# A change to a kernel

A Trainium2 kernel in raw Bass. Each change is traced through the code before it is run; then its result is given, and at the end why.

## The inputs

The reference program's inputs, by name, type and shape:

~~~text
x: float32 [32, 64, 256]
ctx_1024: float32 [32, 64, 128]
fside_BxSx2_0: float32 [32, 64, 2]
L0_xattn_Wq: float32 [256, 256]
L0_xattn_Wkv: float32 [128, 512]
L0_xattn_Wout: float32 [256, 256]
L0_xattn_bout: float32 [256]
L0_ffn_gamma: float32 [256]
L0_ffn_beta: float32 [256]
L0_ffn_mu: float32 [256, 16, 128]
L0_ffn_scale: float32 [1]
L0_ffn_W1: float32 [16, 256, 64]
L0_ffn_b1: float32 [16, 64]
L0_ffn_W2: float32 [16, 64, 256]
L0_ffn_b2: float32 [16, 256]
~~~

## The kernel

This version passes the check below. Parts that the changes do not touch are left out, as marked.

~~~python
import concourse.bass as bass
from concourse import mybir
from contextlib import ExitStack
F32 = mybir.dt.float32
F32R = mybir.dt.float32r
ALU = mybir.AluOpType
ACT = mybir.ActivationFunctionType
AX = mybir.AxisListType
P = 128
BATCH, SEQ, DIM, CDIM = 32, 64, 256, 128
TILES = BATCH * SEQ // P
KD = DIM // P
HEADS, HD = 32, 8
EXPERTS, SLOTS, HID = 16, 128, 64
ES = EXPERTS * SLOTS
AHEAD = 4
BANK = 512
LN_EPS = 1e-5
L2_EPS = 1e-12
ROPE_FREQ = (1.0, 0.01)
SAFE = 80.0
GROUPS = 4
HC = HID + 1
def wait(eng, sem, value):
    if isinstance(value, int) and value <= 0:
        return
    eng.wait_ge(sem, value)
def build(nc, x, ctx_in, pos, Wq, Wkv, Wout, bout, gamma, beta, mu, scale, W1, b1, W2, b2, out):
    ctx = ExitStack()
    with ctx:
        def sb(name, *shape, dt=F32):
            return ctx.enter_context(nc.sbuf_tensor(name, list(shape), dt))
        def split(name, *shape):
            return sb(name + "_h", *shape, dt=F32R), sb(name + "_l", *shape, dt=F32R)
        def sem(name):
            return ctx.enter_context(nc.semaphore(name))
        ident = sb("ident", P, P)
        ones = sb("ones", P, P)
        wqkv = split("wqkv", P, KD + 2, DIM)
        wo = sb("wo", P, KD, DIM)
# ... lines 41 to 58 left out
        xa = sb("xa", P, TILES, DIM)
        ctile = sb("ctile", P, 2, CDIM)
# ... lines 61 to 63 left out
        xn = sb("xn", P, 2, DIM)
        xT = split("xT", P, 3, P)
# ... lines 66 to 76 left out
        oT = sb("oT", P, DIM)
        st2 = sb("st2", P, TILES, 6)
        ln2 = sb("ln2", P, 8, TILES)
# ... lines 80 to 82 left out
        xlT = split("xlT", P, KD, P)
        eb = sb("eb", P, EXPERTS, SLOTS)
# ... lines 85 to 89 left out
        bank = [ctx.enter_context(nc.psum_tensor(f"bank{i}", [P, BANK], F32)) for i in range(8)]
# ... lines 91 to 116 left out
        w12_ready = sem("w12_ready")
        mu_ready = sem("mu_ready")
# ... lines 119 to 130 left out
        xT_filled = sem("xT_filled")
        xT_split = sem("xT_split")
# ... lines 133 to 137 left out
        v_ready = sem("v_ready")
# ... lines 139 to 145 left out
        pT_ready = sem("pT_ready")
# ... lines 147 to 150 left out
        x1_ready = sem("x1_ready")
        st2_ready = sem("st2_ready")
        var_step = sem("var_step")
        var_ready = sem("var_ready")
        r2_step = sem("r2_step")
        r2_ready = sem("r2_ready")
# ... lines 157 to 167 left out
        e_ready = sem("e_ready")
# ... lines 169 to 178 left out
        hn_ready = sem("hn_ready")
# ... lines 180 to 192 left out
        out_d = out.rearrange("b s d -> (b s) d").rearrange("(t p) d -> p t d", p=P)
        def row(v, n):
            return v.rearrange("(a d) -> a d", a=1).broadcast_to([P, n])
        PER = BANK // (2 * HC)
        HG = [range(i, min(i + PER, EXPERTS)) for i in range(0, EXPERTS, PER)]
        GG = [(HG[i][0], HG[min(i + 1, len(HG) - 1)][-1] + 1) for i in range(0, len(HG), 2)]
        HB = (4, 5, 3)
        def flat(t):
            return t[:].rearrange("p a b -> p (a b)")
        wqkv_raw = flat(pT)[:, 0:(KD + 2) * DIM].rearrange("p (k n) -> p k n", n=DIM)
        w1_raw, w2_raw = w12_raw[:, 0, :], w12_raw[:, 1, :]
        musq = [flat(eb), w12_raw[:, 0, :]]
        diag = w12_raw[:, 1, :].rearrange("p (e s) -> p e s", s=P)
# ... lines 206 to 211 left out
        XW = EXPERTS * 2 * HC
# ... lines 213 to 220 left out
            def load_ctx(t, p):
                wait(sp, xT_filled, t - 1)
                sp.dma_start(ctile[:, p, :], ctx_d[:, t, :]).then_inc(ctx_loaded[p], 16)
            def store(t, p):
                sp.wait_ge(yo_ready, t + 1)
                sp.dma_start(out_d[:, t, :], yo[:, p, :]).then_inc(stored[p], 16)
# ... lines 227 to 261 left out
        def _(pool):
# ... lines 263 to 283 left out
            def norm_x(t, p):
                g.tensor_tensor(xc[:, p, :], xa[:, t, :], ln1[:, 4, t].unsqueeze(1).broadcast_to([P, DIM]),
                                ALU.subtract).then_inc(xc_done, 1)
                pool.wait_ge(xc_done, t + 1)
                wait(pool, xT_filled, t - 1)
                g.tensor_tensor(xn[:, p, :], xc[:, p, :], ln1[:, 6, t].unsqueeze(1).broadcast_to([P, DIM]),
                                ALU.mult).then_inc(xn_ready, 1)
                g.tensor_tensor(xa[:, t, :], xa[:, t, :], boutb[:], ALU.add).then_inc(xb_ready, 1)
            def deviations(L, t0, t1, step, base, done):
                rsqrt(L[:, 5, t0:t1], L[:, 6, t0:t1], (L[:, 1, t0:t1], L[:, 3, t0:t1], L[:, 7, t0:t1]), step, base)\
                    .then_inc(done, 1)
            def split_pool(raw, halves, base, done):
                high, low = halves
                g.tensor_copy(high, raw).then_inc(split_step, 1)
                pool.wait_ge(split_step, base + 1)
                g.tensor_tensor(low, raw, high.bitcast(F32), ALU.subtract).then_inc(done, 1)
# ... lines 300 to 309 left out
            R = [mu_r[:, i, :] for i in range(5)]
# ... lines 311 to 330 left out
            split_pool(w2_raw, [flat(h) for h in w2], 3, w12_ready)
            pool.wait_ge(w12_ready, 2)
            g.memset(w12f[:, 0:XW], 0.0).then_inc(xw_step, 1)
            pool.wait_ge(xw_step, 1)
            for b in range(2):
                g.memset(xw[64 * b:64 * b + 64, :, b * HC + HID:b * HC + HC], 1.0).then_inc(xw_const, 1)
            pool.wait_ge(xw_const, 2)
            with pool.Fori(6, TILES // 2) as i:
                for p in range(2):
                    norm_x(i * 2 + p, p)
            pool.wait_ge(var_ready, 1)
            deviations(ln2, 0, TILES - 2, r2_step, 0, r2_ready)
            def affine(t, p):
                pool.wait_ge(z_ready, t + 1)
                g.tensor_tensor(xl[:, p, :], xl[:, p, :], gammab, ALU.mult).then_inc(aff_step, 1)
                pool.wait_ge(aff_step, t + 1)
                g.tensor_tensor(xl[:, p, :], xl[:, p, :], betab, ALU.add).then_inc(xl_ready, 1)
            def row_scale(t, p):
                s = sm2[:, p, :]
                pool.wait_ge(ss_clamped, t + 1)
                rsqrt(s[:, 0:1], s[:, 3:4], (s[:, 1:2], s[:, 2:3], s[:, 4:5]), rn_step, t * 6).then_inc(rn_step, 1)
                pool.wait_ge(rn_step, t * 6 + 6)
                wait(pool, e_ready, (t - 1) * 4)
                g.tensor_tensor(rn[:, p:p + 1], s[:, 3:4], scaleb[:], ALU.mult).then_inc(rn_ready, 1)
            pool.wait_ge(wb_loaded, 64)
            affine(0, 0)
            row_scale(0, 0)
            affine(1, 1)
            for t in range(2):
                row_scale(t + 1, 1 - t)
                affine(t + 2, t)
                if t == 0:
                    pool.wait_ge(var_ready, 2)
                    deviations(ln2, TILES - 2, TILES, r2_step, 5, r2_ready)
            with pool.Fori(1, TILES // 2 - 1) as i:
                for p in range(2):
                    row_scale(i * 2 + p + 1, 1 - p)
                    affine(i * 2 + p + 2, p)
            row_scale(TILES - 1, 1)
        @block.scalar
        def _(act):
# ... lines 372 to 374 left out
            act.wait_ge(wqkv_loaded, 32)
            a.copy(flat(wqkv[0]), flat(wqkv_raw)).then_inc(wqkv_step, 1)
            def exp_group(t, p, gr):
                act.wait_ge(sub_done, t * 4 + gr + 1)
                a.activation(pb[:, p, gr], pb[:, p, gr], ACT.Exp, scale=HD ** -0.5).then_inc(p_ready, 1)
            def pT_copy(t, gr):
                act.wait_ge(pT_filled, t * 4 + gr + 1)
                a.copy(pT[:, 4 * gr:4 * gr + 4, :].rearrange("p a b -> p (a b)"), bank[6 + gr % 2][:])\
                    .then_inc(pT_ready, 1)
            def v_copy(t, p):
                act.wait_ge(v_filled, t + 1)
                wait(act, o_filled, t - 1)
                for b in range(2):
                    for j in range(2):
                        src = bank[5][64 * b:64 * b + 64, 0:DIM].rearrange(
                            "p (m r j d) -> p r m j d", m=8, r=2, j=2)[:, :, :, j, :]
                        dst = vb[64 * j:64 * j + 64, p, b, :, 0:256].rearrange(
                            "p r (m c) -> p r m c", c=32)[:, :, :, 8 * j:8 * j + 8]
                        a.copy(dst, src).then_inc(v_ready, 1)
            def kq_copy(t):
                for half in range(2):
                    act.wait_ge(kq_filled, t * 3 + half + 1)
                    a.copy(kT[:, half], bank[half][:].rearrange("p (j n) -> p j n", j=4)).then_inc(kq_ready, 1)
                act.wait_ge(kq_filled, t * 3 + 3)
                a.copy(qT[:], bank[2][:, 0:DIM].rearrange("p (j n) -> p j n", j=2)).then_inc(kq_ready, 1)
            def step(s, p, before=True, after=True):
                for gr in (0, 1):
                    exp_group(s, p, gr)
                if before:
                    for gr in range(GROUPS):
                        pT_copy(s - 1, gr)
                for gr in (2, 3):
                    exp_group(s, p, gr)
                if after:
                    v_copy(s + 1, 1 - p)
                    kq_copy(s + 1)
            act.wait_ge(consts_dve, 5)
            v_copy(0, 0)
            kq_copy(0)
            step(0, 0, before=False)
            act.wait_ge(mu_loaded, 16)
            for k in range(KD):
                a.activation(musq[k], mu_raw[:, k, :], ACT.Square).then_inc(musq_ready, 1)
            step(1, 1)
            with act.Fori(1, 3) as i:
# ... lines 420 to 423 left out
                a.copy(mu_rb[:, c * BANK:(c + 1) * BANK], bank[6 + c % 2][:]).then_inc(rb_ready, 1)
            with act.Fori(3, TILES // 2 - 1) as i:
                for p in range(2):
                    step(i * 2 + p, p)
            step(TILES - 2, 0)
            step(TILES - 1, 1, after=False)
            for gr in range(GROUPS):
                pT_copy(TILES - 1, gr)
            def sumsq(t, p):
                act.wait_ge(xl_ready, t + 1)
                a.activation(sq, xl[:, p, :], ACT.Square, accum_out=ss[:, p:p + 1]).then_inc(ss_ready, 1)
            def slot_exps(t, p):
                act.wait_ge(rn_ready, t + 1)
                wait(act, es_ready, t)
                for c in range(4):
                    act.wait_ge(l_filled, t * 4 + c + 1)
                    a.activation(eb[:, 4 * c:4 * c + 4, :].rearrange("p a b -> p (a b)"), bank[c % 2][:], ACT.Exp,
                                 scale=rn[:, p:p + 1], bias=nshift[:]).then_inc(e_ready, 1)
            def eT_copy(t):
                for gr in (0, 2):
                    act.wait_ge(eT_filled, t * 4 + gr + 1)
                    a.copy(eT[:, 4 * gr:4 * gr + 4, :].rearrange("p a b -> p (a b)"),
                           bank[(6, 7, 0, 1)[gr]][:]).then_inc(eT_act, 1)
            def gelus(t):
                for i, (e0, e1) in enumerate(GG):
                    act.wait_ge(hn_ready, t * len(HG) + min(2 * i + 2, len(HG)))
                    a.activation(hb[:, e0:e1], hb[:, e0:e1], ACT.Gelu).then_inc(h_ready, 1)
            def gT_high(t):
                for c in range(2):
                    act.wait_ge(g_filled, t * 2 + c + 1)
                    a.copy(gT[0][:, 4 * c:4 * c + 4, :].rearrange("p a b -> p (a b)"), bank[(3, 6)[c]][:])\
                        .then_inc(gT_split, 1)
            def ffn_step(s, p, last=False, sums=True):
                eT_copy(s)
                gelus(s)
                if not last:
                    slot_exps(s + 1, 1 - p)
                gT_high(s)
                if sums:
                    sumsq(s + 2, p)
            act.wait_ge(shift_ready, 1)
            act.wait_ge(w12_ready, 2)
            sumsq(0, 0)
            slot_exps(0, 0)
            sumsq(1, 1)
            with act.Fori(0, TILES // 2 - 1) as i:
                for p in range(2):
                    ffn_step(i * 2 + p, p)
            ffn_step(TILES - 2, 0, sums=False)
            ffn_step(TILES - 1, 1, last=True, sums=False)
        @block.vector
        def _(dve):
# ... lines 476 to 485 left out
            def moments(st, L, t0, t1, var_scale, var_bias, step, base, done):
                L = [L[:, i, t0:t1] for i in range(8)]
                st = [st[:, t0:t1, i] for i in range(6)]
                v.tensor_tensor(L[0], st[1], st[4], ALU.add).then_inc(step, 1)
                v.tensor_tensor(L[1], st[1], st[4], ALU.subtract).then_inc(step, 1)
                v.tensor_tensor(L[2], st[2], st[5], ALU.add).then_inc(step, 1)
                dve.wait_ge(step, base + 3)
                v.tensor_scalar(L[4], L[0], 0.5, None, ALU.mult).then_inc(step, 1)
                v.tensor_tensor(L[3], L[1], L[1], ALU.mult).then_inc(step, 1)
                dve.wait_ge(step, base + 5)
                v.tensor_scalar(L[3], L[3], DIM / 4.0, None, ALU.mult).then_inc(step, 1)
                dve.wait_ge(step, base + 6)
                v.tensor_tensor(L[2], L[2], L[3], ALU.add).then_inc(step, 1)
                dve.wait_ge(step, base + 7)
                v.tensor_scalar(L[5], L[2], var_scale / DIM, var_bias, ALU.mult, ALU.add).then_inc(done, 1)
# ... lines 501 to 505 left out
            PI = 3.141592653589793
            PI32 = 3.1415925
            TURN_HI, ROUND = 6.28125, 12582912.0
            TURN_LO = 2 * PI - TURN_HI
# ... lines 510 to 514 left out
            dve.wait_ge(ang_step, 3)
            v.tensor_scalar(turns[:], ang[:], 1 / (2 * PI), ROUND, ALU.mult, ALU.add).then_inc(ang_step, 1)
            dve.wait_ge(ang_step, 4)
            v.tensor_scalar(turns[:], turns[:], ROUND, None, ALU.subtract).then_inc(ang_step, 1)
            dve.wait_ge(ang_step, 5)
            af, tf = (z[:].rearrange("p a t c f -> p (a t c f)") for z in (ang, turns))
# ... lines 521 to 523 left out
            v.scalar_tensor_tensor(out=af, in0=tf, scalar=-TURN_LO, in1=af, op0=ALU.mult, op1=ALU.add)\
                .then_inc(ang_step, 1)
            dve.wait_ge(ang_step, 7)
            v.tensor_scalar(af, af, PI32, -PI32, ALU.min, ALU.max).then_inc(ang_ready, 1)
            def xT_copy(t):
                dve.wait_ge(xT_filled, t + 1)
                v.tensor_copy(flat(xT[0]), bank[5][:, 0:3 * P]).then_inc(xT_split, 1)
                dve.wait_ge(xT_split, t + 1)
                v.tensor_tensor(flat(xT[1]), bank[5][:, 0:3 * P], flat(xT[0]).bitcast(F32), ALU.subtract)\
                    .then_inc(xT_ready, 1)
            def rope_products(t):
                dve.wait_ge(qk_filled, t + 1)
                src = bank[4][:].rearrange("p (h c) -> p h c", c=8)
                v.tensor_tensor(ra[:], src, cosb[:, t, :].unsqueeze(1).broadcast_to([P, 64, 8]), ALU.mult)\
                    .then_inc(ropeab_done, 1)
                v.tensor_tensor(rb[:], src, sinb[:, t, :].unsqueeze(1).broadcast_to([P, 64, 8]), ALU.mult)\
                    .then_inc(ropeab_done, 1)
            def rope_sums(t):
                dve.wait_ge(ropeab_done, t * 2 + 2)
                for e in range(2):
                    v.tensor_tensor(qr[:].rearrange("p (n e) -> p n e", e=2)[:, :, e],
                                    ra[:, 0:32].rearrange("p h (c e) -> p (h c) e", e=2)[:, :, e],
                                    rb[:, 0:32].rearrange("p h (c e) -> p (h c) e", e=2)[:, :, 1 - e],
                                    ALU.add).then_inc(qk_roped, 1)
                    for half in range(2):
                        dst = kz[:, half].rearrange("p (j r) -> p j r", j=4)[:, :, 0:128].rearrange(
                            "p j (g q) -> p j g q", q=32)[:, :, :, 0:8].rearrange(
                            "p j g (c e) -> p j g c e", e=2)[:, :, :, :, e]
                        ka, kb = (z[:, 32 + 16 * half:48 + 16 * half].rearrange(
                            "p (g j) (c e) -> p j g c e", j=4, e=2) for z in (ra, rb))
                        v.tensor_tensor(dst, ka[:, :, :, :, e], kb[:, :, :, :, 1 - e], ALU.add)\
                            .then_inc(qk_roped, 1)
            def softmax_max(t, gr):
                dve.wait_ge(s_filled, t * 4 + gr + 1)
                v.reduce_max(mx[:, gr, :], bank[gr][:].rearrange("p (h k) -> p h k", k=SEQ), AX.X)\
                    .then_inc(max_done, 1)
            def softmax_sub(t, p, gr):
                dve.wait_ge(max_done, t * 4 + gr + 1)
                v.tensor_tensor(pb[:, p, gr], bank[gr][:].rearrange("p (h k) -> p h k", k=SEQ),
                                mx[:, gr, :].unsqueeze(2).broadcast_to([P, 8, SEQ]), ALU.subtract)\
                    .then_inc(sub_done, 1)
            def softmax(t, p, g0):
                for gr in (g0, g0 + 1):
                    softmax_max(t, gr)
                for gr in (g0, g0 + 1):
                    softmax_sub(t, p, gr)
            def normalise(t):
                dve.wait_ge(o_filled, t + 1)
                v.reciprocal(rc[:], bank[4][:, DIM:2 * DIM]).then_inc(rc_done, 1)
                dve.wait_ge(rc_done, t + 1)
                v.tensor_tensor(oT[:], bank[4][:, 0:DIM], rc[:], ALU.mult).then_inc(oT_ready, 1)
            def residual(t):
                dve.wait_ge(a_filled, t + 1)
                dve.wait_ge(xb_ready, t + 1)
                v.tensor_tensor(xa[:, t, :], bank[6][:, 0:DIM], xa[:, t, :], ALU.add).then_inc(x1_ready, 1)
                dve.wait_ge(x1_ready, t + 1)
                v.bn_stats(st2[:, t, :], xa[:, t, :]).then_inc(st2_ready, 1)
            def step(s, p, before=True, after=True, out=True):
                if after:
                    xT_copy(s + 1)
                if out:
                    residual(s - 2)
                softmax(s, p, 0)
                if after:
                    rope_products(s + 1)
                softmax(s, p, 2)
                if after:
                    rope_sums(s + 1)
                if before:
                    normalise(s - 1)
            dve.wait_ge(wqkv_step, 1)
            v.tensor_tensor(flat(wqkv[1]), flat(wqkv_raw), flat(wqkv[0]).bitcast(F32), ALU.subtract)\
                .then_inc(wqkv_ready, 1)
            xT_copy(0)
            dve.wait_ge(sin_ready, 1)
# ... lines 599 to 612 left out
            dve.wait_ge(shift_step, 2)
            v.tensor_scalar(nshift[:], nshift[:], SAFE, 0.0, ALU.add, ALU.min).then_inc(shift_ready, 1)
            step(0, 0, before=False, out=False)
            step(1, 1, out=False)
            dve.wait_ge(x_loaded[1], 16)
            with dve.Fori(AHEAD // 4, TILES // 4) as i:
                for u in range(4):
                    v.bn_stats(st1[:, i * 4 + u, :], xa[:, i * 4 + u, :]).then_inc(st1_ready, 1)
            dve.wait_ge(st1_ready, TILES)
            moments(st1, ln1, AHEAD, TILES, 1.0, LN_EPS, var1_step, 7, var1_ready)
            dve.wait_ge(muss_ready, 1)
            v.tensor_scalar(mu_r[:, 0, :], bank[6][:, 0:EXPERTS], L2_EPS * L2_EPS, None, ALU.max)\
                .then_inc(muss_clamped, 1)
            with dve.Fori(1, TILES // 2 - 1) as i:
                for p in range(2):
                    step(i * 2 + p, p)
            step(TILES - 2, 0)
            step(TILES - 1, 1, after=False)
            dve.wait_ge(st2_ready, TILES - 2)
            moments(st2, ln2, 0, TILES - 2, 1 + LN_EPS, LN_EPS * LN_EPS, var_step, 0, var_ready)
            def center(t, p):
                wait(dve, xlT_filled, t - 1)
                v.tensor_scalar(xl[:, p, :], xa[:, t, :], ln2[:, 4, t].unsqueeze(1), ln2[:, 6, t].unsqueeze(1),
                                ALU.subtract, ALU.mult).then_inc(z_ready, 1)
            def clamp(t, p):
                dve.wait_ge(ss_ready, t + 1)
                wait(dve, rn_ready, t - 1)
                v.tensor_scalar(sm2[:, p, 0:1], ss[:, p:p + 1], L2_EPS * L2_EPS, None, ALU.max)\
                    .then_inc(ss_clamped, 1)
            def xlT_copy(t):
                dve.wait_ge(xlT_filled, t + 1)
                v.tensor_copy(flat(xlT[0]), bank[2][:, 0:DIM]).then_inc(xlT_split, 1)
                dve.wait_ge(xlT_split, t + 1)
                v.tensor_tensor(flat(xlT[1]), bank[2][:, 0:DIM], flat(xlT[0]).bitcast(F32), ALU.subtract)\
                    .then_inc(xlT_ready, 1)
            def xw_copy(t):
                for c in range(2):
                    dve.wait_ge(xw_filled, t * 2 + c + 1)
                    for b in range(2):
                        rows = slice(64 * b, 64 * b + 64)
                        v.tensor_tensor(xw[rows, 8 * c:8 * c + 8, b * HC:b * HC + HID],
                                        bank[2 + c][rows].rearrange("p (e h) -> p e h", h=HID),
                                        b1b[rows, 8 * c:8 * c + 8, :], ALU.add).then_inc(xw_ready, 1)
            def eT_copy(t, gr):
                dve.wait_ge(eT_filled, t * 4 + gr + 1)
                v.tensor_copy(eT[:, 4 * gr:4 * gr + 4, :].rearrange("p a b -> p (a b)"), bank[(6, 7, 0, 1)[gr]][:])\
                    .then_inc(eT_dve, 1)
            def sums(t, p):
                wait(dve, esT_filled, t)
                dve.wait_ge(e_ready, t * 4 + 4)
                v.reduce_sum(es[:], eb[:], AX.X).then_inc(es_ready, 1)
                dve.wait_ge(es_ready, t + 1)
                v.reduce_sum(rs[:, p, 0:1], es[:], AX.X).then_inc(rs_step, 1)
                dve.wait_ge(rs_step, t * 2 + 1)
                v.reciprocal(rs[:, p, 1:2], rs[:, p, 0:1]).then_inc(rs_step, 1)
            def hidden(t):
                for i, gr in enumerate(HG):
                    n, e0 = len(gr), gr[0]
                    dve.wait_ge(h_filled, t * len(HG) + i + 1)
                    src = bank[HB[i % 3]][:, 0:n * 2 * HC].rearrange("p (n b c) -> p n b c", b=2, c=HC)
                    v.reciprocal(rh[:, e0:e0 + n, :], src[:, :, :, HID]).then_inc(rh_done, 1)
                    dve.wait_ge(rh_done, t * len(HG) + i + 1)
                    v.tensor_tensor(hb[:, e0:e0 + n], src[:, :, :, 0:HID],
                                    rh[:, e0:e0 + n, :].unsqueeze(3).broadcast_to([P, n, 2, HID]),
                                    ALU.mult).then_inc(hn_ready, 1)
            def gT_low(t):
                dve.wait_ge(esT_filled, t + 1)
                v.tensor_copy(esT[:], bank[7][0:EXPERTS, 0:P]).then_inc(esT_ready, 1)
                for c in range(2):
                    high, low = (h[:, 4 * c:4 * c + 4, :].rearrange("p a b -> p (a b)") for h in gT)
                    dve.wait_ge(gT_split, t * 2 + c + 1)
                    v.tensor_tensor(low, bank[(3, 6)[c]][:], high.bitcast(F32), ALU.subtract).then_inc(gT_ready, 1)
            def finish(t, p):
                dve.wait_ge(y_filled, t + 1)
                dve.wait_ge(rs_step, t * 2 + 2)
                if not isinstance(t, int) or t >= 2:
                    dve.wait_ge(stored[p], (t - p) * 8)
                v.scalar_tensor_tensor(out=yo[:, p, :], in0=bank[4][:, 0:DIM], scalar=rs[:, p, 1:2], in1=xa[:, t, :],
                                       op0=ALU.mult, op1=ALU.add).then_inc(yo_ready, 1)
            def ffn_step(s, p, last=False, ahead=True):
                if not last:
                    clamp(s + 1, 1 - p)
                xw_copy(s)
                if not last:
                    xlT_copy(s + 1)
                eT_copy(s, 3)
                eT_copy(s, 1)
                hidden(s)
                if ahead:
                    center(s + 2, p)
                gT_low(s)
                if not last:
                    sums(s + 1, 1 - p)
                finish(s, p)
            residual(TILES - 2)
            dve.wait_ge(r2_ready, 1)
            center(0, 0)
            center(1, 1)
            normalise(TILES - 1)
            clamp(0, 0)
            xlT_copy(0)
            residual(TILES - 1)
            dve.wait_ge(st2_ready, TILES)
            moments(st2, ln2, TILES - 2, TILES, 1 + LN_EPS, LN_EPS * LN_EPS, var_step, 7, var_ready)
            dve.wait_ge(wb_loaded, 64)
            dve.wait_ge(xw_const, 2)
            sums(0, 0)
            ffn_step(0, 0)
            ffn_step(1, 1)
            dve.wait_ge(r2_ready, 2)
            with dve.Fori(1, TILES // 2 - 1) as i:
                for p in range(2):
                    ffn_step(i * 2 + p, p)
            ffn_step(TILES - 2, 0, ahead=False)
            ffn_step(TILES - 1, 1, last=True, ahead=False)
        @block.tensor
        def _(pe):
            mm = nc.tensor.matmul
            pe.wait_ge(consts_pool, 4)
            def mm3(o, a, b, first=True, last=True):
                mm(o, a[1], b[0], start=first, stop=False)
                mm(o, a[0], b[1], start=False, stop=False)
                return mm(o, a[0], b[0], start=False, stop=last)
            def transpose_x(t, p):
                pe.wait_ge(xn_ready, t + 1)
                pe.wait_ge(ctx_loaded[p], (t - p) * 8 + 16)
                wait(pe, v_ready, t * 4)
                for k in range(KD):
                    nc.tensor.transpose(bank[5][:, k * P:(k + 1) * P], xn[:, p, k * P:(k + 1) * P], ident[:])
                nc.tensor.transpose(bank[5][:, 2 * P:3 * P], ctile[:, p, :], ident[:]).then_inc(xT_filled, 1)
            def project_qk(t):
                pe.wait_ge(xT_ready, t + 1)
                wait(pe, oT_ready, t - 2)
                for k in range(KD):
                    mm3(bank[4][:, 0:DIM], [h[:, k, :] for h in xT], [h[:, k, :] for h in wqkv],
                        first=(k == 0), last=(k == KD - 1))
                mm3(bank[4][:, DIM:2 * DIM], [h[:, KD, :] for h in xT], [h[:, KD, :] for h in wqkv])\
                    .then_inc(qk_filled, 1)
            def project_v(t):
                mm3(bank[5][:, 0:DIM], [h[:, KD, :] for h in xT], [h[:, KD + 1, :] for h in wqkv])\
                    .then_inc(v_filled, 1)
            def transpose_kq(t):
                pe.wait_ge(qk_roped, t * 6 + 6)
                wait(pe, sub_done, t * 4)
                for half in range(2):
                    for j in range(4):
                        m = nc.tensor.transpose(bank[half][:, j * P:(j + 1) * P], kz[:, half, j * P:(j + 1) * P],
                                                ident[:])
                    m.then_inc(kq_filled, 1)
                for k in range(KD):
                    m = nc.tensor.transpose(bank[2][:, k * P:(k + 1) * P], qr[:, k * P:(k + 1) * P], ident[:])
                m.then_inc(kq_filled, 1)
            def logits(t):
                pe.wait_ge(kq_ready, t * 3 + 3)
                wait(pe, sub_done, t * 4)
                for g0 in (0, 2):
                    for half in range(2):
                        for b in range(2):
                            for g in (g0, g0 + 1):
                                rows, cols = slice(32 * g, 32 * g + 32), slice(64 * b, 64 * b + 64)
                                m = mm(bank[g][cols, 256 * half:256 * half + 256].rearrange("p (j n) -> p j n", j=4),
                                       qT[rows, half, cols], kT[rows, half, :, cols], start=True, stop=True)
                                if half and b:
                                    m.then_inc(s_filled, 1)
            def transpose_p(t, p):
                for gr in range(GROUPS):
                    pe.wait_ge(p_ready, t * 4 + gr + 1)
                    if gr == 0:
                        wait(pe, x1_ready, t)
                    if gr >= 2:
                        pe.wait_ge(pT_ready, t * 4 + gr - 1)
                    for i in range(4):
                        m = nc.tensor.transpose(bank[6 + gr % 2][:, i * P:(i + 1) * P],
                                                pb[:, p, gr, 2 * i:2 * i + 2, :].rearrange("p h k -> p (h k)"),
                                                ident[:])
                    m.then_inc(pT_filled, 1)
            def attend(t, p, roped=True):
                pe.wait_ge(pT_ready, t * 4 + 4)
                pe.wait_ge(v_ready, t * 4 + 4)
                if roped:
                    pe.wait_ge(ropeab_done, t * 2 + 6)
                else:
                    pe.wait_ge(oT_ready, t)
                for half in range(2):
                    for b in range(2):
                        for what in range(2):
                            for r in range(2):
                                for g in range(GROUPS):
                                    m_ = half * GROUPS + g
                                    c = 256 * r + 32 * m_
                                    lhs = hone[:, r, :] if what else \
                                        vb[:, p, b].rearrange("p r c -> p (r c)")[:, c:c + 32]
                                    c = what * DIM + half * P + b * 64
                                    m = mm(bank[4][32 * g:32 * g + 32, c:c + 64], lhs,
                                           pT[:, 4 * g + 2 * half + r, b * 64:b * 64 + 64],
                                           start=(r == 0), stop=(r == 1))
                m.then_inc(o_filled, 1)
            def project_out(t):
                pe.wait_ge(oT_ready, t + 1)
                for k in range(KD):
                    m = mm(bank[6][:, 0:DIM], oT[:, k * P:(k + 1) * P], wo[:, k, :], start=(k == 0), stop=(k == KD - 1))
                m.then_inc(a_filled, 1)
            def step(s, p, before=True, after=True, out=True):
                if after:
                    transpose_x(s + 1, 1 - p)
                if out:
                    project_out(s - 2)
                logits(s)
                if after:
                    project_qk(s + 1)
                if before:
                    transpose_p(s - 1, 1 - p)
                if after:
                    project_v(s + 1)
                if before:
                    attend(s - 1, 1 - p, roped=after)
                if after:
                    transpose_kq(s + 1)
            transpose_x(0, 0)
            pe.wait_ge(wqkv_ready, 1)
            project_qk(0)
            project_v(0)
            transpose_kq(0)
            step(0, 0, before=False, out=False)
            step(1, 1, out=False)
            pe.wait_ge(musq_ready, 2)
            for e in range(EXPERTS):
                for k in range(KD):
                    m = mm(bank[6][:, e:e + 1], musq[k][:, e * SLOTS:(e + 1) * SLOTS], ones[:, 0:1],
                           start=(k == 0), stop=(k == KD - 1))
            m.then_inc(muss_ready, 1)
            pe.wait_ge(muss_clamped, 1)
            pe.wait_ge(wo_loaded, 16)
            with pe.Fori(1, 3) as i:
                for p in range(2):
                    step(i * 2 + p, p)
            pe.wait_ge(diag_ready, 1)
            for c in range(4):
                if c >= 2:
                    pe.wait_ge(rb_ready, c - 1)
                mm(bank[6 + c % 2][:], ones[:], diag[:, 4 * c:4 * c + 4, :].rearrange("p e s -> p (e s)"),
                   start=True, stop=True).then_inc(rb_filled, 1)
            pe.wait_ge(rb_ready, 4)
            with pe.Fori(3, TILES // 2 - 1) as i:
                for p in range(2):
                    step(i * 2 + p, p)
            step(TILES - 2, 0)
            step(TILES - 1, 1, after=False)
            project_out(TILES - 2)
            transpose_p(TILES - 1, 1)
            attend(TILES - 1, 1, roped=False)
            def transpose_xl(t, p):
                pe.wait_ge(xl_ready, t + 1)
                wait(pe, xw_ready, t * 4 - 2)
                for k in range(KD):
                    m = nc.tensor.transpose(bank[2][:, k * P:(k + 1) * P], xl[:, p, k * P:(k + 1) * P], ident[:])
                m.then_inc(xlT_filled, 1)
            def slot_logits(t):
                pe.wait_ge(xlT_ready, t + 1)
                for c in range(4):
                    if c < 2:
                        wait(pe, (eT_act, eT_dve)[c], (t * 2, t * 2 - 1)[c])
                    else:
                        pe.wait_ge(e_ready, t * 4 + c - 1)
                    for k in range(KD):
                        m = mm3(bank[c % 2][:], [h[:, k, :] for h in xlT],
                                [h[:, k, c * BANK:(c + 1) * BANK] for h in mun], first=(k == 0), last=(k == KD - 1))
                    m.then_inc(l_filled, 1)
            def expand(t):
                for c in range(2):
                    for k in range(KD):
                        m = mm3(bank[2 + c][:], [h[:, k, :] for h in xlT],
                                [h[:, k, c * BANK:(c + 1) * BANK] for h in w1], first=(k == 0), last=(k == KD - 1))
                    m.then_inc(xw_filled, 1)
            def transpose_e(t):
                for gr in range(4):
                    pe.wait_ge(e_ready, t * 4 + gr + 1)
                    for i in range(4):
                        m = nc.tensor.transpose(bank[(6, 7, 0, 1)[gr]][:, i * P:(i + 1) * P], eb[:, 4 * gr + i, :],
                                                ident[:])
                    m.then_inc(eT_filled, 1)
            def dispatch(t):
                pe.wait_ge(xw_ready, t * 4 + 4)
                for i, gr in enumerate(HG):
                    if i == 0:
                        wait(pe, yo_ready, t)
                    if i >= 3:
                        pe.wait_ge(hn_ready, t * len(HG) + i - 2)
                    for n, e in enumerate(gr):
                        m = mm(bank[HB[i % 3]][:, n * 2 * HC:(n + 1) * 2 * HC], eb[:, e, :], xw[:, e, :],
                               start=True, stop=True)
                    m.then_inc(h_filled, 1)
            def combine(t):
                pe.wait_ge(es_ready, t + 1)
                pe.wait_ge(eT_act, t * 2 + 2)
                pe.wait_ge(eT_dve, t * 2 + 2)
                nc.tensor.transpose(bank[7][0:EXPERTS, 0:P], es[:], ident[:]).then_inc(esT_filled, 1)
                pe.wait_ge(h_ready, t * len(GG) + len(GG))
                for c in range(2):
                    for i in range(4):
                        for b in range(2):
                            for r in range(2):
                                e = 8 * c + 2 * i + r
                                m = mm((bank[3], bank[6])[c][64 * r:64 * r + 64, i * P + b * 64:i * P + b * 64 + 64],
                                       hb[:, e, b, :], eT[:, e, b * 64:b * 64 + 64], start=True, stop=True)
                    m.then_inc(g_filled, 1)
            def contract(t):
                pe.wait_ge(esT_ready, t + 1)
                mm(bank[4][:, 0:DIM], esT[:], b2s[:], start=True, stop=False)
                for i in range(EXPERTS // 2):
                    pe.wait_ge(gT_ready, t * 2 + i // 4 + 1)
                    m = mm3(bank[4][:, 0:DIM], [h[:, i, :] for h in gT], [h[:, i, :] for h in w2],
                            first=False, last=(i == EXPERTS // 2 - 1))
                m.then_inc(y_filled, 1)
            def ffn_step(s, p, last=False):
                expand(s)
                transpose_e(s)
                if not last:
                    transpose_xl(s + 1, 1 - p)
                dispatch(s)
                if not last:
                    slot_logits(s + 1)
                combine(s)
                contract(s)
            pe.wait_ge(wb_loaded, 64)
            pe.wait_ge(sub_done, TILES * 4)
            transpose_xl(0, 0)
            pe.wait_ge(mu_ready, 2)
            slot_logits(0)
            project_out(TILES - 1)
            pe.wait_ge(w12_ready, 2)
            pe.wait_ge(x1_ready, TILES)
            ffn_step(0, 0)
            ffn_step(1, 1)
            with pe.Fori(1, TILES // 2 - 1) as i:
                for p in range(2):
                    ffn_step(i * 2 + p, p)
            ffn_step(TILES - 2, 0)
            ffn_step(TILES - 1, 1, last=True)
_INS = ['x', 'ctx_1024', 'fside_BxSx2_0', 'L0_xattn_Wq', 'L0_xattn_Wkv', 'L0_xattn_Wout', 'L0_xattn_bout',
        'L0_ffn_gamma', 'L0_ffn_beta', 'L0_ffn_mu', 'L0_ffn_scale', 'L0_ffn_W1', 'L0_ffn_b1', 'L0_ffn_W2',
        'L0_ffn_b2']
def kernel(**inputs):
# ... lines 956 to 961 left out
    for name in _INS:
        a = _np.ascontiguousarray(inputs[name])
        arrays[f"in_{name}"] = a
        args.append(nc.dram_tensor(f"in_{name}", a.shape, _mybir.dt.from_np(a.dtype), kind="ExternalInput").ap())
    out = nc.dram_tensor("out", (BATCH, SEQ, DIM), F32, kind="ExternalOutput").ap()
# ... lines 967 to 970 left out
~~~

## The check

Each version is built for the chip and then run in the instruction-level simulator with its race detector on. The run must end, and the outputs must be finite and agree with the reference within bounds. A version can fail by a data race, a semaphore race, a deadlock, NaN or inf, wrong values, a read of memory that it has not written, or a refusal by the build. The simulator fills memory that was never written with NaN and refuses most reads of bytes that still belong to an earlier tile. The race detector takes semaphore waits and drains, with what follows from them, as order. Queue order serves between TensorE's matmuls and transposes, except in the row-tile case below; on another engine it does not order a compute instruction's write after an earlier compute instruction's read, whatever the distance. It also counts as data races, when nothing orders them, two engines on one PSUM bank and 32-partition quadrant, reads included; two matmuls from different row tiles of one tiling mode into one bank and quadrant; and two Pool instructions in which different Q7 cores both read or both write the same 16 partitions, the cores being counted from each operand's start partition. A wait on an engine's compute instruction covers its earlier compute instructions. Most reads of SBUF or PSUM bytes last written under another tensor's name are refused, padding included.

## Change 1, to the kernel above

~~~diff
--- before.py
+++ after.py
@@ -196,6 +196,7 @@
         PER = BANK // (2 * HC)
         HG = [range(i, min(i + PER, EXPERTS)) for i in range(0, EXPERTS, PER)]
         GG = [(HG[i][0], HG[min(i + 1, len(HG) - 1)][-1] + 1) for i in range(0, len(HG), 2)]
+        LB = (0, 1, 2, 5)
         HB = (4, 5, 3)
         def flat(t):
             return t[:].rearrange("p a b -> p (a b)")
@@ -339,7 +340,7 @@
                 for p in range(2):
                     norm_x(i * 2 + p, p)
             pool.wait_ge(var_ready, 1)
-            deviations(ln2, 0, TILES - 2, r2_step, 0, r2_ready)
+            deviations(ln2, 0, TILES - 4, r2_step, 0, r2_ready)
             def affine(t, p):
                 pool.wait_ge(z_ready, t + 1)
                 g.tensor_tensor(xl[:, p, :], xl[:, p, :], gammab, ALU.mult).then_inc(aff_step, 1)
@@ -361,7 +362,7 @@
                 affine(t + 2, t)
                 if t == 0:
                     pool.wait_ge(var_ready, 2)
-                    deviations(ln2, TILES - 2, TILES, r2_step, 5, r2_ready)
+                    deviations(ln2, TILES - 4, TILES, r2_step, 5, r2_ready)
             with pool.Fori(1, TILES // 2 - 1) as i:
                 for p in range(2):
                     row_scale(i * 2 + p + 1, 1 - p)
@@ -386,7 +387,7 @@
                 wait(act, o_filled, t - 1)
                 for b in range(2):
                     for j in range(2):
-                        src = bank[5][64 * b:64 * b + 64, 0:DIM].rearrange(
+                        src = bank[6][64 * b:64 * b + 64, 0:DIM].rearrange(
                             "p (m r j d) -> p r m j d", m=8, r=2, j=2)[:, :, :, j, :]
                         dst = vb[64 * j:64 * j + 64, p, b, :, 0:256].rearrange(
                             "p r (m c) -> p r m c", c=32)[:, :, :, 8 * j:8 * j + 8]
@@ -406,11 +407,11 @@
                 for gr in (2, 3):
                     exp_group(s, p, gr)
                 if after:
+                    kq_copy(s + 1)
                     v_copy(s + 1, 1 - p)
-                    kq_copy(s + 1)
             act.wait_ge(consts_dve, 5)
+            kq_copy(0)
             v_copy(0, 0)
-            kq_copy(0)
             step(0, 0, before=False)
             act.wait_ge(mu_loaded, 16)
             for k in range(KD):
@@ -427,8 +428,6 @@
                     step(i * 2 + p, p)
             step(TILES - 2, 0)
             step(TILES - 1, 1, after=False)
-            for gr in range(GROUPS):
-                pT_copy(TILES - 1, gr)
             def sumsq(t, p):
                 act.wait_ge(xl_ready, t + 1)
                 a.activation(sq, xl[:, p, :], ACT.Square, accum_out=ss[:, p:p + 1]).then_inc(ss_ready, 1)
@@ -437,7 +436,7 @@
                 wait(act, es_ready, t)
                 for c in range(4):
                     act.wait_ge(l_filled, t * 4 + c + 1)
-                    a.activation(eb[:, 4 * c:4 * c + 4, :].rearrange("p a b -> p (a b)"), bank[c % 2][:], ACT.Exp,
+                    a.activation(eb[:, 4 * c:4 * c + 4, :].rearrange("p a b -> p (a b)"), bank[LB[c]][:], ACT.Exp,
                                  scale=rn[:, p:p + 1], bias=nshift[:]).then_inc(e_ready, 1)
             def eT_copy(t):
                 for gr in (0, 2):
@@ -465,6 +464,8 @@
             act.wait_ge(w12_ready, 2)
             sumsq(0, 0)
             slot_exps(0, 0)
+            for gr in range(GROUPS):
+                pT_copy(TILES - 1, gr)
             sumsq(1, 1)
             with act.Fori(0, TILES // 2 - 1) as i:
                 for p in range(2):
@@ -527,9 +528,9 @@
             v.tensor_scalar(af, af, PI32, -PI32, ALU.min, ALU.max).then_inc(ang_ready, 1)
             def xT_copy(t):
                 dve.wait_ge(xT_filled, t + 1)
-                v.tensor_copy(flat(xT[0]), bank[5][:, 0:3 * P]).then_inc(xT_split, 1)
+                v.tensor_copy(flat(xT[0]), bank[7][:, 0:3 * P]).then_inc(xT_split, 1)
                 dve.wait_ge(xT_split, t + 1)
-                v.tensor_tensor(flat(xT[1]), bank[5][:, 0:3 * P], flat(xT[0]).bitcast(F32), ALU.subtract)\
+                v.tensor_tensor(flat(xT[1]), bank[7][:, 0:3 * P], flat(xT[0]).bitcast(F32), ALU.subtract)\
                     .then_inc(xT_ready, 1)
             def rope_products(t):
                 dve.wait_ge(qk_filled, t + 1)
@@ -572,23 +573,23 @@
                 v.reciprocal(rc[:], bank[4][:, DIM:2 * DIM]).then_inc(rc_done, 1)
                 dve.wait_ge(rc_done, t + 1)
                 v.tensor_tensor(oT[:], bank[4][:, 0:DIM], rc[:], ALU.mult).then_inc(oT_ready, 1)
-            def residual(t):
+            def residual(t, b=5):
                 dve.wait_ge(a_filled, t + 1)
                 dve.wait_ge(xb_ready, t + 1)
-                v.tensor_tensor(xa[:, t, :], bank[6][:, 0:DIM], xa[:, t, :], ALU.add).then_inc(x1_ready, 1)
+                v.tensor_tensor(xa[:, t, :], bank[b][:, 0:DIM], xa[:, t, :], ALU.add).then_inc(x1_ready, 1)
                 dve.wait_ge(x1_ready, t + 1)
                 v.bn_stats(st2[:, t, :], xa[:, t, :]).then_inc(st2_ready, 1)
             def step(s, p, before=True, after=True, out=True):
                 if after:
                     xT_copy(s + 1)
-                if out:
-                    residual(s - 2)
                 softmax(s, p, 0)
                 if after:
                     rope_products(s + 1)
                 softmax(s, p, 2)
                 if after:
                     rope_sums(s + 1)
+                if out:
+                    residual(s - 2)
                 if before:
                     normalise(s - 1)
             dve.wait_ge(wqkv_step, 1)
@@ -626,10 +627,9 @@
             with dve.Fori(1, TILES // 2 - 1) as i:
                 for p in range(2):
                     step(i * 2 + p, p)
+            dve.wait_ge(st2_ready, TILES - 4)
+            moments(st2, ln2, 0, TILES - 4, 1 + LN_EPS, LN_EPS * LN_EPS, var_step, 0, var_ready)
             step(TILES - 2, 0)
-            step(TILES - 1, 1, after=False)
-            dve.wait_ge(st2_ready, TILES - 2)
-            moments(st2, ln2, 0, TILES - 2, 1 + LN_EPS, LN_EPS * LN_EPS, var_step, 0, var_ready)
             def center(t, p):
                 wait(dve, xlT_filled, t - 1)
                 v.tensor_scalar(xl[:, p, :], xa[:, t, :], ln2[:, 4, t].unsqueeze(1), ln2[:, 6, t].unsqueeze(1),
@@ -667,6 +667,8 @@
                 v.reciprocal(rs[:, p, 1:2], rs[:, p, 0:1]).then_inc(rs_step, 1)
             def hidden(t):
                 for i, gr in enumerate(HG):
+                    if i == 3:
+                        eT_copy(t, 3)
                     n, e0 = len(gr), gr[0]
                     dve.wait_ge(h_filled, t * len(HG) + i + 1)
                     src = bank[HB[i % 3]][:, 0:n * 2 * HC].rearrange("p (n b c) -> p n b c", b=2, c=HC)
@@ -695,28 +697,31 @@
                 xw_copy(s)
                 if not last:
                     xlT_copy(s + 1)
-                eT_copy(s, 3)
+                hidden(s)
                 eT_copy(s, 1)
-                hidden(s)
                 if ahead:
                     center(s + 2, p)
                 gT_low(s)
                 if not last:
                     sums(s + 1, 1 - p)
                 finish(s, p)
-            residual(TILES - 2)
+            softmax(TILES - 1, 1, 0)
+            softmax(TILES - 1, 1, 2)
             dve.wait_ge(r2_ready, 1)
             center(0, 0)
             center(1, 1)
-            normalise(TILES - 1)
+            residual(TILES - 3)
+            xlT_copy(0)
             clamp(0, 0)
-            xlT_copy(0)
-            residual(TILES - 1)
-            dve.wait_ge(st2_ready, TILES)
-            moments(st2, ln2, TILES - 2, TILES, 1 + LN_EPS, LN_EPS * LN_EPS, var_step, 7, var_ready)
+            normalise(TILES - 2)
+            residual(TILES - 2, 3)
             dve.wait_ge(wb_loaded, 64)
             dve.wait_ge(xw_const, 2)
             sums(0, 0)
+            normalise(TILES - 1)
+            residual(TILES - 1, 6)
+            dve.wait_ge(st2_ready, TILES)
+            moments(st2, ln2, TILES - 4, TILES, 1 + LN_EPS, LN_EPS * LN_EPS, var_step, 7, var_ready)
             ffn_step(0, 0)
             ffn_step(1, 1)
             dve.wait_ge(r2_ready, 2)
@@ -736,10 +741,10 @@
             def transpose_x(t, p):
                 pe.wait_ge(xn_ready, t + 1)
                 pe.wait_ge(ctx_loaded[p], (t - p) * 8 + 16)
-                wait(pe, v_ready, t * 4)
+                wait(pe, pT_ready, (t - 2) * 4)
                 for k in range(KD):
-                    nc.tensor.transpose(bank[5][:, k * P:(k + 1) * P], xn[:, p, k * P:(k + 1) * P], ident[:])
-                nc.tensor.transpose(bank[5][:, 2 * P:3 * P], ctile[:, p, :], ident[:]).then_inc(xT_filled, 1)
+                    nc.tensor.transpose(bank[7][:, k * P:(k + 1) * P], xn[:, p, k * P:(k + 1) * P], ident[:])
+                nc.tensor.transpose(bank[7][:, 2 * P:3 * P], ctile[:, p, :], ident[:]).then_inc(xT_filled, 1)
             def project_qk(t):
                 pe.wait_ge(xT_ready, t + 1)
                 wait(pe, oT_ready, t - 2)
@@ -749,7 +754,8 @@
                 mm3(bank[4][:, DIM:2 * DIM], [h[:, KD, :] for h in xT], [h[:, KD, :] for h in wqkv])\
                     .then_inc(qk_filled, 1)
             def project_v(t):
-                mm3(bank[5][:, 0:DIM], [h[:, KD, :] for h in xT], [h[:, KD + 1, :] for h in wqkv])\
+                wait(pe, pT_ready, (t - 1) * 4)
+                mm3(bank[6][:, 0:DIM], [h[:, KD, :] for h in xT], [h[:, KD + 1, :] for h in wqkv])\
                     .then_inc(v_filled, 1)
             def transpose_kq(t):
                 pe.wait_ge(qk_roped, t * 6 + 6)
@@ -774,11 +780,10 @@
                                        qT[rows, half, cols], kT[rows, half, :, cols], start=True, stop=True)
                                 if half and b:
                                     m.then_inc(s_filled, 1)
-            def transpose_p(t, p):
+            def transpose_p(t, p, more=True):
+                pe.wait_ge(v_ready, t * 4 + (8 if more else 4))
                 for gr in range(GROUPS):
                     pe.wait_ge(p_ready, t * 4 + gr + 1)
-                    if gr == 0:
-                        wait(pe, x1_ready, t)
                     if gr >= 2:
                         pe.wait_ge(pT_ready, t * 4 + gr - 1)
                     for i in range(4):
@@ -807,35 +812,35 @@
                                            pT[:, 4 * g + 2 * half + r, b * 64:b * 64 + 64],
                                            start=(r == 0), stop=(r == 1))
                 m.then_inc(o_filled, 1)
-            def project_out(t):
+            def project_out(t, b=5):
                 pe.wait_ge(oT_ready, t + 1)
+                wait(pe, x1_ready, t)
                 for k in range(KD):
-                    m = mm(bank[6][:, 0:DIM], oT[:, k * P:(k + 1) * P], wo[:, k, :], start=(k == 0), stop=(k == KD - 1))
+                    m = mm(bank[b][:, 0:DIM], oT[:, k * P:(k + 1) * P], wo[:, k, :], start=(k == 0), stop=(k == KD - 1))
                 m.then_inc(a_filled, 1)
             def step(s, p, before=True, after=True, out=True):
                 if after:
                     transpose_x(s + 1, 1 - p)
-                if out:
-                    project_out(s - 2)
                 logits(s)
                 if after:
                     project_qk(s + 1)
+                if out:
+                    project_out(s - 2)
                 if before:
                     transpose_p(s - 1, 1 - p)
-                if after:
-                    project_v(s + 1)
-                if before:
                     attend(s - 1, 1 - p, roped=after)
                 if after:
                     transpose_kq(s + 1)
+                    project_v(s + 1)
             transpose_x(0, 0)
             pe.wait_ge(wqkv_ready, 1)
             project_qk(0)
+            transpose_kq(0)
             project_v(0)
-            transpose_kq(0)
             step(0, 0, before=False, out=False)
             step(1, 1, out=False)
             pe.wait_ge(musq_ready, 2)
+            pe.wait_ge(v_ready, 12)
             for e in range(EXPERTS):
                 for k in range(KD):
                     m = mm(bank[6][:, e:e + 1], musq[k][:, e * SLOTS:(e + 1) * SLOTS], ones[:, 0:1],
@@ -847,6 +852,7 @@
                 for p in range(2):
                     step(i * 2 + p, p)
             pe.wait_ge(diag_ready, 1)
+            pe.wait_ge(v_ready, 28)
             for c in range(4):
                 if c >= 2:
                     pe.wait_ge(rb_ready, c - 1)
@@ -857,10 +863,6 @@
                 for p in range(2):
                     step(i * 2 + p, p)
             step(TILES - 2, 0)
-            step(TILES - 1, 1, after=False)
-            project_out(TILES - 2)
-            transpose_p(TILES - 1, 1)
-            attend(TILES - 1, 1, roped=False)
             def transpose_xl(t, p):
                 pe.wait_ge(xl_ready, t + 1)
                 wait(pe, xw_ready, t * 4 - 2)
@@ -872,13 +874,14 @@
                 for c in range(4):
                     if c < 2:
                         wait(pe, (eT_act, eT_dve)[c], (t * 2, t * 2 - 1)[c])
-                    else:
-                        pe.wait_ge(e_ready, t * 4 + c - 1)
+                    elif c == 3:
+                        wait(pe, hn_ready, (t - 1) * len(HG) + 5)
                     for k in range(KD):
-                        m = mm3(bank[c % 2][:], [h[:, k, :] for h in xlT],
+                        m = mm3(bank[LB[c]][:], [h[:, k, :] for h in xlT],
                                 [h[:, k, c * BANK:(c + 1) * BANK] for h in mun], first=(k == 0), last=(k == KD - 1))
                     m.then_inc(l_filled, 1)
             def expand(t):
+                pe.wait_ge(e_ready, t * 4 + 3)
                 for c in range(2):
                     for k in range(KD):
                         m = mm3(bank[2 + c][:], [h[:, k, :] for h in xlT],
@@ -924,8 +927,9 @@
                     m = mm3(bank[4][:, 0:DIM], [h[:, i, :] for h in gT], [h[:, i, :] for h in w2],
                             first=False, last=(i == EXPERTS // 2 - 1))
                 m.then_inc(y_filled, 1)
-            def ffn_step(s, p, last=False):
-                expand(s)
+            def ffn_step(s, p, last=False, expanded=False):
+                if not expanded:
+                    expand(s)
                 transpose_e(s)
                 if not last:
                     transpose_xl(s + 1, 1 - p)
@@ -935,14 +939,24 @@
                 combine(s)
                 contract(s)
             pe.wait_ge(wb_loaded, 64)
+            pe.wait_ge(mu_ready, 2)
+            pe.wait_ge(w12_ready, 2)
+            logits(TILES - 1)
+            project_out(TILES - 3)
+            transpose_p(TILES - 2, 0)
             pe.wait_ge(sub_done, TILES * 4)
             transpose_xl(0, 0)
-            pe.wait_ge(mu_ready, 2)
+            attend(TILES - 2, 0, roped=False)
+            pe.wait_ge(x1_ready, TILES - 2)
             slot_logits(0)
-            project_out(TILES - 1)
-            pe.wait_ge(w12_ready, 2)
+            project_out(TILES - 2, 3)
+            transpose_p(TILES - 1, 1, more=False)
+            attend(TILES - 1, 1, roped=False)
+            pe.wait_ge(x1_ready, TILES - 1)
+            expand(0)
+            project_out(TILES - 1, 6)
             pe.wait_ge(x1_ready, TILES)
-            ffn_step(0, 0)
+            ffn_step(0, 0, expanded=True)
             ffn_step(1, 1)
             with pe.Fori(1, TILES // 2 - 1) as i:
                 for p in range(2):
~~~

### Trace

1. Hunks in order.
- `LB = (0, 1, 2, 5)` is added: banks for slot logits.
- Pool `deviations` splits ln2 at TILES-4 instead of TILES-2 (TILES = 16).
- ACT: `v_copy` reads bank 6 instead of 5, `kq_copy` goes before `v_copy`, `slot_exps` reads `bank[LB[c]]`, and `pT_copy(15)` moves after `slot_exps(0, 0)`.
- DVE: `xT_copy` reads bank 7, and `residual` reads bank 5 by default and moves later in `step`. The first `moments` covers 0..11 before `step(14)`. `eT_copy(t, 3)` moves inside `hidden`, and the tail is reordered.
- PE: `transpose_x` goes to bank 7 and waits on pT_ready instead of v_ready. `project_v` goes to bank 6 with a pT_ready wait and moves to the end of `step`. `transpose_p` gains a v_ready wait and loses its x1_ready wait. `project_out` goes to bank 5, waits on x1_ready and moves. v_ready waits 12 and 28 are added. `slot_logits`, `expand` and the tail are rearranged.

2. Bank 7, steady state. Step s writes it in `transpose_x(s+1)`, then in `transpose_p(s-1)` groups 1 and 3. The first waits pT_ready >= (s-1)*4. At s=2 that is 4, so `pT_copy(0)` is done; at s=14 it is 52, so tile 12 is copied. DVE's reads of tile s+1 end before `project_qk(s+1)` passes `pe.wait_ge(xT_ready, t + 1)`, which stands ahead of `transpose_p`. Bank 7 is ordered in both directions.

3. Bank 6, steady state. `transpose_p(s-1)` waits v_ready >= (s-1)*4+8 = 4(s+1), which covers `v_copy(s)`. `project_v(s+1)` waits pT_ready >= 4s, which covers `pT_copy(s-1)`. At s=2 these are 12 and 8; at s=14 they are 60 and 56. From s=1 on, `project_v(s+1)` also stands behind that step's `transpose_p` wait, so `v_copy(s)` has been read out. The chain therefore leans on `transpose_p` being present.

4. Is it present on the first trip? `step(0, 0, before=False, out=False)` skips `transpose_p` and `attend`. The prologue runs `project_v(0)`, which writes bank 6 columns 0:256, and `v_copy(0, 0)` on ACT reads them. PE then runs `transpose_x(1)`, `logits(0)`, `project_qk(1)`, `transpose_kq(1)`, `project_v(1)`, the last writing the same columns of bank 6. Its own line is `wait(pe, pT_ready, (t - 1) * 4)` with t=1, value 0, and `wait` returns at once for value <= 0.

5. Question: does another wait in that step cover `v_copy(0)`?
- `transpose_x(1)`: xn_ready 2 (Pool), ctx_loaded[1] (a DMA), pT_ready -4, skipped. The old `wait(pe, v_ready, t * 4)`, value 4, was the covering line and is gone.
- `logits(0)`: kq_ready 3, from `kq_copy(0)`. ACT now runs `kq_copy(0)` before `v_copy(0, 0)`, so this wait covers nothing after it.
- `project_qk(1)`: xT_ready 2 (DVE); oT_ready -1 is skipped.
- `transpose_kq(1)`: qk_roped 12 and sub_done 4, both DVE.

6. Can the DVE waits carry the order through ACT? In DVE `step(0)`, `xT_copy(1)` waits xT_filled, `softmax_max` s_filled, `softmax_sub` max_done, `rope_products(1)` qk_filled and `rope_sums(1)` ropeab_done. All come from PE or DVE. ACT's next instructions after `v_copy(0)` are `exp_group(0, ...)`, which need sub_done from this same DVE step; they raise p_ready, which nothing in PE's step 0 waits for. The DVE prologue is partly left out (lines 599 to 612). Only a wait there on v_ready itself, or on an engine that had waited for it, could help, since ACT issues nothing else between `v_copy(0)` and those exps. No printed line suggests one.

7. Consequence: ACT's four reads of bank 6 and PE's matmuls of `project_v(1)` have no semaphore path between them. They touch the same bank, the same quadrants and the same bytes. The Trainium skill's PSUM page states that the hardware does not arbitrate between two engines on one bank and quadrant, and a colliding read returns wrong data. The checker counts the pair as a race whatever the actual timing, although `transpose_kq(1)` probably delays PE long enough in practice.

8. The remaining bank handovers. Before the musq matmuls, `pe.wait_ge(v_ready, 12)` covers `v_copy(2)`. Before the rb matmuls, v_ready 28 covers `v_copy(6)` and the earlier `pT_copy(4)`. Bank 5: `wait(pe, x1_ready, t)` covers `residual(t-1)`. `oT` is rewritten by `normalise(s-1)` only after `residual(s-2)` has waited a_filled s-1. These hold.

9. Statistics. After DVE's loop, `residual(11)` is the last, so st2_ready reaches 12 = TILES-4. The second `moments` waits 16 with base 7 after seven increments. `center` reads tiles 0 to 3 before r2_ready 2, inside the first range. The split closes.

10. Tail, for a cycle. PE `logits(15)` feeds `softmax(15)`; ACT's exps then allow `pT_copy(14)`, so `transpose_p(14)` and `attend(14)` finish. `center(0)` and `affine(0)` feed `transpose_xl(0)`. `slot_logits(0)` uses banks 0, 1, 2 and 5 after xlT_ready and x1_ready 14. `pT_copy(15)` stands behind `slot_exps(0)`, whose logits PE has already issued. `sums(0)` waits e_ready 4 before `normalise(15)`, and x1_ready 15 guards `expand(0)` on bank 3. No loop of waits appears.

11. Feed-forward steady state. HC = 65 gives PER = 3 and six groups. Bank 5 holds groups 1 and 4, and `slot_logits(t)` c=3 waits hn_ready (t-1)*6+5, which covers group 4. Bank 1 is freed by the first eT_dve of a tile, still `eT_copy(t, 3)`, matching t*2-1. `expand` waits e_ready t*4+3 for bank 2. These close.

12. Forecast: the steady state, tail and statistics look sound. The one fault met is in the first step, where `project_v(1)` overwrites bank 6 with no wait covering `v_copy(0)`. It is unordered on every schedule, so a data race should be reported. The remaining doubt is the unseen DVE prologue.

Verdict before the run: it fails with a data race (chance of passing: 9 in 100).

### Result

The version failed with a data race.

~~~text
PsumBankConflict: PSUM bank conflict (core 0): PE WRITE(bank6) and the earlier Activation READ(bank6) both use PSUM bank 6, partitions 0-31, and nothing orders them: the earlier instruction is Activation instruction #7 and engine PE is only synchronized with Activation instructions through #5.
Prior Instruction I-585 : ACT TensorCopy out=[dt.float32@vb_set+139272:[[2176, 64], [272, 2], [32, 8], [1, 8]]] in=[dt.float32@bank6_set+8:[[512, 64], [16, 2], [32, 8], [1, 8]]]  update:S[v_ready]++1
Current Instruction I-2158 :  PE Matmult out=[dt.float32@bank6_set:[[512, 128], [1, 256]]] in=[dt.float32r@wqkv_h_set+768:[[1024, 128], [1, 256]], dt.float32r@xT_l_set+256:[[384, 128], [1, 128]]] start_tensor_calc=True stop_tensor_calc=False tile_size=(128, 128) tile_position=(0, 0) 
~~~

## Trying a fix

Step 5 of the trace found this fault. The bank6 read by I-585, Activation #7, belongs to v_copy(0, 0), and I-2158 is the first matmul of project_v(1). PE is synchronized only through Activation #5, so project_v must itself wait for v_ready at 4.

~~~diff
--- before.py
+++ after.py
@@ -756,4 +756,5 @@
             def project_v(t):
                 wait(pe, pT_ready, (t - 1) * 4)
+                wait(pe, v_ready, t * 4)
                 mm3(bank[6][:, 0:DIM], [h[:, KD, :] for h in xT], [h[:, KD + 1, :] for h in wqkv])\
                     .then_inc(v_filled, 1)
~~~

At t=1 the new wait counts all four reads of v_copy(0); at t=0 it is skipped. Later it asks for v_copy(t-1), which transpose_p already awaited. Increments of v_copy(t) need v_filled from the guarded matmuls, so they come after the wait, and no cycle arises: v_copy(0) needs only work issued before. The remaining risk is a second fault in the rearranged tail or beside a left-out line; recounting the printed bank handovers met none. Chance of passing: 86 in 100.

The patched version passed the check.

The pass confirms that the added v_ready wait orders the pair and that nothing else in this check fails; the patched version was not run on a chip. It cures the fault and keeps the whole change. At t=2 and later it adds no order, since `transpose_p` already asked for that count. The try's "`project_v` must itself wait" is too strong: the same wait in `transpose_x`, where it stood before, comes earlier in PE's queue and would also order the pair.

## Why change 1 failed

The deciding rule is the check's: two engines on one PSUM bank and quadrant need an order, reads included. The Trainium skill's PSUM page says that such an overlap raises an error and corrupts reads. Before the change, `wait(pe, v_ready, t * 4)` in `transpose_x` protected the bank, and `kq_copy` standing after `v_copy` covered `project_v` as well. Whether the two would overlap on a chip was not tested.

The trace in hindsight. Steps 4 to 6 decided it and hold: the skipped value 0, the missing `transpose_p` in step 0, and no other wait that reaches `v_copy(0)`. Step 6 left the unseen DVE prologue open; the message settles that nothing there orders the pair. Step 7's remark that `transpose_kq(1)` probably delays PE was a guess about timing, and no run tested it. The pass of the patched version supports steps 8 to 11 in the simulator only.

To carry over. When a change removes or moves a wait that guards a PSUM buffer, or reorders the consumer's copies whose semaphores other waits count, check that each rewrite is still ordered after the last reader, directly or through other waits. Check the first trips separately, where steady-state waits are skipped or have value 0.
